# A change to a kernel

A Trainium2 kernel in raw Bass. Each change is traced through the code before it is run; then its result is given, and at the end why.

## The inputs

From the reference program:

~~~python
kernel_name = 'mk_gnn_resnorm_d2_gnn_r32_e8f6f0'
~~~

The reference program's inputs, by name, type and shape:

~~~text
x: float32 [512, 256]
src: int32 [16384]
dst: int32 [16384]
edge_attr_512: float32 [16384, 512]
L0_gnn_m0_w: float32 [512, 256]
L0_gnn_m0_b: float32 [256]
L0_gnn_m1_w: float32 [256, 256]
L0_gnn_m1_b: float32 [256]
L0_gnn_m2_w: float32 [256, 256]
L0_gnn_m2_b: float32 [256]
L0_gnn_d0_w: float32 [256, 1024]
L0_gnn_d0_b: float32 [1024]
L0_gnn_d1_w: float32 [1024, 1024]
L0_gnn_d1_b: float32 [1024]
L0_gnn_d2_w: float32 [1024, 256]
L0_gnn_d2_b: float32 [256]
L0_gnn_ln1_g: float32 [256]
L0_gnn_ln1_b: float32 [256]
L0_gnn_ln2_g: float32 [256]
L0_gnn_ln2_b: float32 [256]
L1_gnn_Wq: float32 [256, 256]
L1_gnn_Wk: float32 [256, 256]
L1_gnn_Wv: float32 [256, 256]
L1_gnn_O_w: float32 [256, 256]
L1_gnn_O_b: float32 [256]
L1_gnn_ln1_w: float32 [256]
L1_gnn_ln1_b: float32 [256]
L1_gnn_f1_w: float32 [256, 512]
L1_gnn_f1_b: float32 [512]
L1_gnn_f2_w: float32 [512, 256]
L1_gnn_f2_b: float32 [256]
L1_gnn_ln2_w: float32 [256]
L1_gnn_ln2_b: float32 [256]
L1_gnn_gru_w_ih: float32 [256, 768]
L1_gnn_gru_w_hh: float32 [256, 768]
L1_gnn_gru_b_ih: float32 [768]
L1_gnn_gru_b_hh: float32 [768]
~~~

## The kernel

This version passes the check below. Parts that the changes do not touch are left out, as marked.

~~~python
from contextlib import ExitStack
import concourse.bass as bass
from concourse import mybir
F32 = mybir.dt.float32
F32R = mybir.dt.float32r
BF16 = mybir.dt.bfloat16
FP16 = mybir.dt.float16
I32 = mybir.dt.int32
ALU = mybir.AluOpType
ACT = mybir.ActivationFunctionType
AX_X = mybir.AxisListType.X
P = 128
N = 512
H = 256
# ... lines 15 to 25 left out
NC = N // P
# ... lines 27 to 29 left out
SORT_BLOCKS = (4,) * 6 + (3,) * 2
SORTS = len(SORT_BLOCKS)
SORT_FIRST = tuple(sum(SORT_BLOCKS[:s]) for s in range(SORTS))
COLS_SORT = max(SORT_BLOCKS) * TB
TILES = COLS_SORT + NC - 1
CHUNK = 5
SORT_TILES = tuple(n * TB + NC - 1 for n in SORT_BLOCKS)
CHUNKS = [(s, c, min(CHUNK, SORT_TILES[s] - c * CHUNK)) for s in range(SORTS) for c in range(-(-SORT_TILES[s] // CHUNK))]
# ... lines 38 to 41 left out
COUNT_AFTER = (6, 13, 20, 26)
COUNTS = len(COUNT_AFTER) + 1
# ... lines 44 to 59 left out
def gnn_kernel(nc, x_rows_d, edges_d, src_d, dst_d, w0_d, w1_d, w2_d, m2b_d, cols_d, rows_d, d0_d, d1_d, d2_d,
               wqk_d, wv_d, wo_d, f1_d, f2_d, wih_d, whh_d, out_d):
    ctx = ExitStack()
    with ctx:
        mem = [ctx]
        def sb(name, shape, dt=F32):
            return mem[0].enter_context(nc.sbuf_tensor(name, shape, dt))
        def sem(name):
            return ctx.enter_context(nc.semaphore(name))
# ... lines 69 to 79 left out
        group_hot = sb("group_hot", [P, NC, SORTS, 2 * COLS_SORT - 1], BF16)
        before_me = sb("before_me", [P, P], BF16)
        all_ones = sb("all_ones", [P, P], BF16)
        group_n = sb("group_n", [P, NC, SORTS])
        group_i = sb("group_i", [P, NC, SORTS], I32)
        group_at = sb("group_at", [P, NC, SORTS])
        sort_row = sb("sort_row", [P, SORTS])
        group_row = sb("group_row", [P, NC, SORTS])
        tile_no = sb("tile_no", [P, SORTS, TB, CHUNK])
        tile_past = sb("tile_past", [P, 3, SORTS, TB, CHUNK])
        rank = sb("rank", [P, NC, SORTS, COLS_SORT])
        pad_place = sb("pad_place", [P, SORTS, PADS], I32)
        pad_no = sb("pad_no", [P, 1, SORTS, PADS])
        pad_row = sb("pad_row", [P, SORTS, PADS])
        pad_past = sb("pad_past", [P, PADS, SORTS, PADS])
        pad_n = sb("pad_n", [P, SORTS, PADS])
        before_n = sb("before_n", [P, PADS, SORTS])
        place_f = sb("place_f", [P, SORTS * COLS_SORT])
# ... lines 98 to 109 left out
        w_raw = sb("w_raw", [P, (KE + 2 * KH) * H])
        w_hi_mem = ExitStack()
        mem[0] = w_hi_mem
        w_hi = sb("w_hi", [P, (KE + 2 * KH) * H], F32R)
        w_hi_mem.close()
        mem[0] = edge_mem
        w_hi_free = sb("w_hi_free", [P, (KE + 2 * KH) * H], I32)
        w_lo = sb("w_lo", [P, (KE + 2 * KH) * H], F32R)
        m2b = sb("m2b", [P, H])
        x_raw_mem = ExitStack()
        mem[0] = x_raw_mem
        x_raw = sb("x_raw", [P, 2, KE, BLK])
        x_raw_mem.close()
        mem[0] = edge_mem
        x_free = sb("x_free", [P, 2, KE, BLK], F32R)
        x_hi = sb("x_hi", [P, 2, KE, BLK], F32R)
        x_lo = sb("x_lo", [P, 2, KE, BLK], F32R)
        m_out = sb("m_out", [P, KH, BLK])
        m0_hi = sb("m0_hi", [P, KH, BLK], F32R)
        m0_lo = sb("m0_lo", [P, KH, BLK], F32R)
        m1_hi = sb("m1_hi", [P, KH, BLK], F32R)
        m1_lo = sb("m1_lo", [P, KH, BLK], F32R)
# ... lines 132 to 141 stand in the diff
        no_weight = sb("no_weight", [P, P], FP16)
        tile_group = sb("tile_group", [P, SORTS, TB, CHUNK], I32)
# ... lines 144 to 149 stand in the diff
        direct_hi = [flat(x_free, 0)[:, 0:HALF_X], flat(x_hi, 1)[:, 0:HALF_X]]
        direct_lo = [flat(x_free, 0)[:, HALF_X:], flat(x_hi, 1)[:, HALF_X:]]
        direct_hi, direct_lo = ([x.rearrange("p (t n) -> p t n", t=TB) for x in xs] for xs in (direct_hi, direct_lo))
        part, part_late = w_raw[:, 2 * N:3 * N].bitcast(I32), w_hi_free[:, 0:N]
        edge_mem.close()
        node_mem = ExitStack()
        mem[0] = node_mem
        rows = sb("rows", [P, NROWS])
        res = sb("res", [P, NC, H])
        hat = sb("hat", [P, NC, H])
        stats = sb("stats", [P, NC, 6])
        mean_var = sb("mean_var", [P, NC, 2])
        norm_cols = sb("norm_cols", [P, 3, NC])
        rstd, var_eps, minus_half = (norm_cols[:, i] for i in range(3))
        skip = sb("skip", [P, NC, H])
        xp = sb("xp", [P, NC, H])
        act_T = sb("act_T", [P, KH, N])
        bias_sum = sb("bias_sum", [P, 2, H])
        w_ih = sb("w_ih", [P, KH, 3 * H])
        w_hh = sb("w_hh", [P, KH, 3 * H])
        node_mlp_mem = ExitStack()
        mem[0] = node_mlp_mem
# ... lines 172 to 187 left out
        wo = sb("wo", [P, KH, H])
        f1_w = sb("f1_w", [P, KH, 2 * H])
        f2_w = sb("f2_w", [P, 4, H])
        qk_rows = sb("qk_rows", [P, NC, 2 * H])
        v_rows = sb("v_rows", [P, NC, H])
        cand = sb("cand", [P, NC, H])
        prod01 = sb("prod01", [P, 2, HEADS * HEADS * DH])
        probs = sb("probs", [P, NC, HEADS, HEADS])
        top = sb("top", [P, NC * HEADS])
        total = sb("total", [P, NC * HEADS])
        x1 = sb("x1", [P, NC, H])
        h_rows = sb("h_rows", [P, NC, H])
        f1_T = sb("f1_T", [P, 4, N])
        wqk_turned = sb("wqk_turned", [P, KH, 2 * H])
        wv_turned = sb("wv_turned", [P, KH, H])
        b_hi_lo = sb("b_hi_lo", [P, 4 * H], F32R)
        two_ones = sb("two_ones", [P, P], F32R)
        prod = (prod01[:, 0], prod01[:, 1], prod2[:], f1_T[:].rearrange("p k n -> p (k n)"))
        rz = prod01[:, 0].rearrange("p (c n) -> p c n", c=NC)
        one_less_z = prod01[:, 1, 0:NC * H].rearrange("p (c f) -> p c f", c=NC)
        kept = prod01[:, 1, NC * H:].rearrange("p (c f) -> p c f", c=NC)
        second_mem.close()
# ... lines 210 to 218 stand in the diff
        D1_BANK = (4, 5, 2, 3)
        GRU_BANKS = (0, 4, 6, 0)
        NODE_HALF = (range(0, NC // 2), range(NC // 2, NC))
        NH = N // 2
        HALF = (slice(0, NH), slice(NH, N))
        def col(name, i):
            at, _ = COLS[name]
            return cols[:, at + i:at + i + 1]
        def span(name):
            at, size = ROWS[name]
            return at, at + size
        def row(name, lo=0, n=None):
            at, size = ROWS[name]
            return rows[:, at + lo:at + lo + (n or size)]
        def product_rows(c):
            return ps[:, 4 + c, 0:H]
        def sum_rows(c):
            return group_sum[:, c]
        def turned_bank(half, k):
            return ps[:, 2 + half, k * NH:(k + 1) * NH]
        def row_half(r):
            return r.rearrange("p (a f) -> p a f", a=1).to_broadcast([P, NC // 2, H])
        def bias_row(i):
            return bias_sum[:, i]
        def row_all(name):
            return row(name).rearrange("p (a f) -> p a f", a=1).to_broadcast([P, NC, H])
        x_loaded = [sem("x_loaded0"), sem("x_loaded1")]
        x0_loaded = [sem("x0_loaded0"), sem("x0_loaded1")]
        w_loaded = [sem(f"w_loaded{g}") for g in range(4)]
        m2b_loaded, idx_loaded = sem("m2b_loaded"), sem("idx_loaded")
        cols_loaded, early_loaded, rows_loaded = sem("cols_loaded"), sem("early_loaded"), sem("rows_loaded")
        d1_loaded = sem("d1_loaded")
        d2_loaded, second_loaded = sem("d2_loaded"), sem("second_loaded")
        consts = sem("consts")
        ident_zero, ident_ready = sem("ident_zero"), sem("ident_ready")
        w_hi_done, w_split = sem("w_hi_done"), sem("w_split")
        idx_step, group_ready, ranked = sem("idx_step"), sem("group_ready"), sem("ranked")
        placed, pads_placed = sem("placed"), sem("pads_placed")
        x_hi_done, x_lo_done = sem("x_hi_done"), sem("x_lo_done")
        l0_done, l1_done, l2_done = sem("l0_done"), sem("l1_done"), sem("l2_done")
        gelu0, gelu1, gelu2 = sem("gelu0"), sem("gelu1"), sem("gelu2")
        gelu0_hi, gelu1_hi = sem("gelu0_hi"), sem("gelu1_hi")
        lo0_done, lo1_done = sem("lo0_done"), sem("lo1_done")
        m2_biased, ids_in = sem("m2_biased"), sem("ids_in")
        padded = [sem(f"padded{s}") for s in range(SORTS)]
        scattered = [sem("scattered0"), sem("scattered1")]
# ... lines 265 to 272 stand in the diff
        gelu_out, gelu_split = sem("gelu_out"), sem("gelu_split")
        d1w_hi_done, d1w_split = sem("d1w_hi_done"), sem("d1w_split")
        d2w_hi_done, d2w_split = sem("d2w_hi_done"), sem("d2w_split")
        qkv_done, qkv_out = sem("qkv_done"), sem("qkv_out")
        scores_ready, exp_done = sem("scores_ready"), sem("exp_done")
        prod_ready, prod_summed = sem("prod_ready"), sem("prod_summed")
        x1_out, x1_ready, gathered = sem("x1_out"), sem("x1_ready"), sem("gathered")
        rz_weights = sem("rz_weights")
        wqk_ready, wv_ready = sem("wqk_ready"), sem("wv_ready")
        bias_sums, b_hi_done, b_split = sem("bias_sums"), sem("b_hi_done"), sem("b_split")
        o_done, f1_done, f1_relu, f2_done = sem("o_done"), sem("f1_done"), sem("f1_relu"), sem("f2_done")
        gru_loaded, rz_done = sem("gru_loaded"), sem("rz_done")
        gru_done, rz_sig = sem("gru_done"), sem("rz_sig")
        cand_ready, cand_tanh = sem("cand_ready"), sem("cand_tanh")
        out_ready, out_stored = sem("out_ready"), sem("out_stored")
        dve_step = sem("dve_step")
        var_ready, rstd_ready, halves = sem("var_ready"), sem("rstd_ready"), sem("halves")
        W = [slice(g * KH * H, (g + 1) * KH * H) for g in range(4)]
        K_HALF = (slice(0, KE // 2), slice(KE // 2, KE))
        block = ctx.enter_context(nc.Block())
        def wait(eng, s, value):
            if not isinstance(value, int) or value > 0:
                eng.wait_ge(s, value)
        LAG_PREP, LAG_SUM = 5, 6
        FIRST_PADS = 3
        COUNTS_OUT_AT = tuple(q + LAG_SUM + 1 for q in COUNT_AFTER[:-1])
# ... lines 299 to 304 left out
        def place_of(b, t):
            sort = max(s for s in range(SORTS) if SORT_FIRST[s] <= b)
            return sort * COLS_SORT + (b - SORT_FIRST[sort]) * TB + t
        @block.sync
        def _(sp):
# ... lines 310 to 312 left out
            def reload(q):
# ... lines 314 to 321 left out
                at = (sort * TILES + CHUNK * c) * P
# ... lines 323 to 332 left out
            for b in range(NBLK):
                if b + 3 < NBLK:
                    load_x(b + 3)
                if b == NBLK - 6:
                    sp.dma_start(x_rows[:].rearrange("p c f -> p (c f)"), x_rows_d).then_inc(early_loaded, 16)
                    sp.dma_start(d0_w[:].rearrange("p a b -> p (a b)"), d0_d).then_inc(early_loaded, 16)
                    for s in range(SORTS):
# ... lines 340 to 351 left out
            sp.wait_ge(count_step, 1 + 4 * COUNTS)
# ... lines 353 to 362 left out
        def _(pool):
# ... lines 364 to 366 left out
            pool.memset(all_ones[:], 1.0).then_inc(ident_zero, 1)
# ... lines 368 to 370 left out
            pool.affine_select(out=before_me[:], in_=all_ones[:], compare_op=ALU.is_gt, fill=0.0, base=0,
# ... lines 372 to 374 left out
            pool.iota(sort_row[:], [[TILES * P, SORTS]], base=0, channel_multiplier=0,
                      allow_small_or_imprecise_dtypes=True)
            pool.iota(pad_no[:], [[0, 1], [0, SORTS], [P, PADS]], base=0, channel_multiplier=1,
                      allow_small_or_imprecise_dtypes=True)
            pool.iota(pad_row[:], [[TILES * P, SORTS], [P, PADS]], base=0, channel_multiplier=1,
                      allow_small_or_imprecise_dtypes=True)
            pool.iota(tile_no[:], [[0, SORTS], [CHUNK, TB], [1, CHUNK]], base=0, channel_multiplier=0,
                      allow_small_or_imprecise_dtypes=True).then_inc(consts, 1)
            pool.memset(count[:], 0.0).then_inc(count_step, 1)
            for b in range(DIRECT[0]):
# ... lines 385 to 391 left out
                for i in range(max(2 * (b - FIRST_PADS), 0), min(2 * (b - FIRST_PADS) + 2, PADS * SORTS)):
# ... lines 393 to 411 left out
            inverse_std(NODE_HALF[0])
            inverse_std(NODE_HALF[1])
# ... lines 414 to 416 left out
            for half in range(2):
                inverse_std(NODE_HALF[half])
                inverse_std(NODE_HALF[half])
            for _ in ("o", "f2"):
                for half in range(2):
                    inverse_std(NODE_HALF[half])
# ... lines 423 to 425 left out
        def _(act):
# ... lines 427 to 430 left out
            def round_x(b):
                for h in range(2):
# ... lines 433 to 435 left out
                    nc.scalar.activation(x_hi[:, b % 2, K_HALF[h]], x_raw[:, b % 2, K_HALF[h]],
                                         ACT.Copy).then_inc(x_hi_done, 1)
            def gelu(done, out_hi, bank, bias, rest_done, rests, hi_signal, signal, b, m):
                act.wait_ge(done, 2 * b + m + 1)
                nc.scalar.activation(out_hi[:, m], ps[:, bank], ACT.Gelu, bias=col(bias, m)).then_inc(hi_signal, 1)
                wait(act, rest_done, rests)
                nc.scalar.activation(m_out[:, m], ps[:, bank], ACT.Gelu, bias=col(bias, m)).then_inc(signal, 1)
# ... lines 443 to 446 left out
            def gelu_2(b, h):
                act.wait_ge(m2_biased, 2 * b + h + 1)
                if h == 0:
                    wait(act, scattered[b % 2], 64 * (b // 2))
                two = slice(2 * h, 2 * h + 2)
                rows_in = m2_in[:, h].rearrange("p (t f) -> p t f", t=2)
                last = nc.scalar.activation(m2[:, b % 2, two, 0:H], rows_in, ACT.Gelu)
                if b in DIRECT:
                    i = DIRECT.index(b)
                    act.wait_ge(x_lo_done, 2 * DIRECT[0] + 2)
                    act.wait_ge(l0_done, 2 * b + 2)
                    last = nc.scalar.activation(direct_hi[i][:, two], rows_in, ACT.Gelu)
                last.then_inc(gelu2, 1)
            def round_sorted(q):
                _, _, n = CHUNKS[q]
                act.wait_ge(reloaded[q % 2], 16 * (q // 2 + 1))
                wait(act, sorted_summed, q - 1)
                nc.scalar.activation(sorted_hi[:, q % 2, 0:n], sorted_raw[:, q % 2, 0:n, 0:H],
                                     ACT.Copy).then_inc(sorted_hi_done, 1)
            def counts_out(s):
                if s < COUNTS - 2:
                    act.wait_ge(sorted_summed, COUNT_AFTER[s] + 1)
                else:
                    act.wait_ge(direct_summed, s - COUNTS + 3)
                if s < COUNTS - 1:
# ... lines 472 to 478 stand in the diff
                if g < 2:
                    act.wait_ge(x0_loaded[g], 16)
                    nc.scalar.activation(x_hi[:, 0, K_HALF[g]], x_raw[:, 0, K_HALF[g]], ACT.Copy).then_inc(x_hi_done, 1)
            act.wait_ge(cols_loaded, 16)
            round_x(1)
            gelu_0(0, 0)
            gelu_0(0, 1)
            round_x(2)
# ... lines 487 to 492 stand in the diff
                if b >= LAG_PREP:
                    round_sorted(b - LAG_PREP)
                gelu_2(b, 0)
                gelu_2(b, 1)
                gelu_0(b + 1, 1)
                if b + 3 < NBLK:
                    round_x(b + 3)
            round_sorted(NQ - 4)
            gelu_1(NBLK - 1, 0)
            gelu_1(NBLK - 1, 1)
# ... lines 503 to 508 stand in the diff
            turned = [0]
            def affine(half, scale, bias):
                turned[0] += 1
                act.wait_ge(hat_turned, turned[0])
                for k in range(KH):
                    out, src = act_T[:, k, HALF[half]], turned_bank(half, k)
                    if scale:
                        nc.scalar.activation(out, src, ACT.Identity, bias=col(bias, k),
                                             scale=col(scale, k)).then_inc(act_ready, 1)
                    else:
                        nc.scalar.activation(out, src, ACT.Copy).then_inc(act_ready, 1)
            def round_d1w(m):
                if m >= 2:
                    act.wait_ge(d1_done, m - 1)
                nc.scalar.activation(d1w_hi[:, m % 2], d1_w[:, :, m * P:(m + 1) * P], ACT.Copy).then_inc(d1w_hi_done, 1)
            def gelu_split_out(i, out, bias, hi):
                if i >= 4:
                    act.wait_ge(gelu_split, i - 3)
                nc.scalar.activation(d_T[:, i % 4, 0:hi.shape[-1]], out, ACT.Gelu, bias=bias)
                nc.scalar.activation(hi, out, ACT.Gelu, bias=bias).then_inc(gelu_out, 1)
            act.wait_ge(early_loaded, 48)
            affine(0, "ln1_g", "ln1_b")
            counts_out(COUNTS - 1)
            for i in range(2 * KD):
# ... lines 533 to 539 left out
                gelu_split_out(i, ps[:, D0_BANK[m % 4], 0:NH], col("d0_b", m), d0_hi[:, m, HALF[half]])
            for m in range(KD):
                act.wait_ge(d1_done, m + 1)
                gelu_split_out(2 * KD + m, ps[:, D1_BANK[m % 4]], col("d1_b", m), d1_hi[:, m])
                if m + 2 < KD:
                    round_d1w(m + 2)
                if m in (3, 4):
                    act.wait_ge(d2_loaded, 16)
                    ks = slice((m - 3) * 4, (m - 3) * 4 + 4)
                    nc.scalar.activation(d2w_hi[:, ks], d2_w[:, ks], ACT.Copy).then_inc(d2w_hi_done, 1)
            act.wait_ge(bias_sums, 5)
            for out, at in ((b_hi_lo[0:33, 0:3 * H], span("b_ih")), (b_hi_lo[0:33, 3 * H:], (span("b_hh")[0] + 2 * H, span("b_hh")[1]))):
                nc.scalar.activation(out, rows[0:33, slice(*at)], ACT.Copy).then_inc(b_hi_done, 1)
            def qkv(c):
                act.wait_ge(qkv_done, c + 1)
                nc.scalar.activation(qk_rows[:, c], ps[:, c % 2], ACT.Copy).then_inc(qkv_out, 1)
                nc.scalar.activation(v_rows[:, c], ps[:, 4 + c % 2, 0:H], ACT.Copy).then_inc(qkv_out, 1)
            act.wait_ge(second_loaded, SECOND)
            act.wait_ge(d2_done, NC)
            nc.scalar.activation(wqk_turned[:].rearrange("p k (t d h) -> p (k t) d h", t=2, h=HEADS),
                                 wqk[:].rearrange("p k (t h d) -> p (k t) d h", t=2, h=HEADS),
                                 ACT.Copy).then_inc(wqk_ready, 1)
            def exponential(c, at):
                act.wait_ge(scores_ready, at)
                nc.scalar.activation(probs[:, c], probs[:, c], ACT.Exp, scale=float(DH) ** -0.5).then_inc(exp_done, 1)
            def sums_out(c, at):
                act.wait_ge(prod_summed, at)
                nc.scalar.activation(x1[:, c], ps[:, OUT_BANK[c], 0:H], ACT.Copy).then_inc(x1_out, 1)
            affine(0, None, None)
            nc.scalar.activation(top[:, 0:1], cols[:, 0:1], ACT.Exp, scale=0.0)
            qkv(0)
            qkv(1)
            nc.scalar.activation(wv_turned[:].rearrange("p k (d g) -> p k d g", g=HEADS),
                                 wv[:].rearrange("p k (g d) -> p k d g", g=HEADS), ACT.Copy).then_inc(wv_ready, 1)
# ... lines 574 to 585 left out
            for half in range(2):
                affine(half, "t_ln1_w", "t_ln1_b")
                for pair in range(2):
                    act.wait_ge(f1_done, 2 * half + pair + 1)
                    for m in (2 * pair, 2 * pair + 1):
                        nc.scalar.activation(f1_T[:, m, HALF[half]], ps[:, pair, (m % 2) * NH:(m % 2 + 1) * NH], ACT.Relu,
                                             bias=col("f1_b", m)).then_inc(f1_relu, 1)
            affine(0, "t_ln2_w", "t_ln2_b")
            for c in range(NC):
                act.wait_ge(rz_done, c + 1)
                nc.scalar.activation(rz[:, c], ps[:, GRU_BANKS[c]], ACT.Sigmoid)
                nc.scalar.activation(one_less_z[:, c], ps[:, GRU_BANKS[c], H:2 * H], ACT.Sigmoid,
                                     scale=-1.0).then_inc(rz_sig, 1)
# ... lines 599 to 603 left out
        def _(dve):
# ... lines 605 to 619 left out
            GROUP, LOCAL, FAR, NEAR = range(4)
            def group_edges():
                dve.wait_ge(idx_loaded, 32)
                idx(nc.vector.tensor_scalar(part_i[:, GROUP], src_i[:], 7, None, ALU.logical_shift_right))
                idx(nc.vector.tensor_scalar(part_i[:, LOCAL], src_i[:], P - 1, None, ALU.bitwise_and))
                idx(nc.vector.tensor_scalar(part_i[:, FAR], dst_i[:], 8, None, ALU.logical_shift_right))
                idx(nc.vector.tensor_scalar(part_i[:, NEAR], dst_i[:], 2 * P - 1, None, ALU.bitwise_and))
                dve.wait_ge(consts, 1)
                idx_wait()
                for size in sorted(set(SORT_BLOCKS), reverse=True):
                    sorts = [s for s in range(SORTS) if SORT_BLOCKS[s] == size]
                    first, past = SORT_FIRST[sorts[0]] * TB, (SORT_FIRST[sorts[-1]] + size) * TB
                    groups = part_i[:, GROUP, first:past].rearrange("p (s c) -> p s c", c=size * TB)
                    for g in range(NC):
                        last = nc.vector.tensor_scalar(
                            group_hot[:, g, sorts[0]:sorts[-1] + 1, COLS_SORT - 1:COLS_SORT - 1 + size * TB], groups, float(g),
                            None, ALU.is_equal)
                last.then_inc(group_ready, 1)
                idx(nc.vector.tensor_copy(direct_src[:], src_i[:, DIRECT[0] * TB:]))
                idx(nc.vector.tensor_copy(iota[:], iota_i[:]))
                idx(nc.vector.tensor_copy(edge_id[:, :, 0], part_i[:, LOCAL]))
                idx(nc.vector.tensor_copy(edge_id[:, :, 1], part_i[:, NEAR]))
# ... lines 642 to 648 stand in the diff
                idx_wait()
                idx(nc.vector.tensor_scalar(group_i[:], group_n[:], float(P - 1), None, ALU.add))
                idx_wait()
                idx(nc.vector.tensor_scalar(group_i[:], group_i[:], 7, None, ALU.logical_shift_right))
                idx_wait()
                idx(nc.vector.tensor_scalar(group_at[:, 0], group_i[:, 0], 0.0, None, ALU.mult))
                idx(nc.vector.tensor_copy(group_at[:, 1], group_i[:, 0]))
                idx_wait()
                for g in (2, 3):
                    idx(nc.vector.tensor_tensor(group_at[:, g], group_at[:, g - 1], group_i[:, g - 1], ALU.add))
                    idx_wait()
                row_s = sort_row[:].rearrange("p (a s) -> p a s", a=1).to_broadcast([P, NC, SORTS])
                idx(nc.vector.scalar_tensor_tensor(group_row[:], group_at[:], float(P), row_s, ALU.mult, ALU.add))
                idx_wait()
            def group_tiles():
                one = slice(0, 1)
                for g in (1, 2, 3):
                    at = group_at[one, g].rearrange("p (s a b) -> p s a b", a=1, b=1).to_broadcast([1, SORTS, TB, CHUNK])
                    idx(nc.vector.tensor_tensor(tile_past[one, g - 1], tile_no[one], at, ALU.is_ge))
                idx_wait()
                idx(nc.vector.tensor_tensor(tile_past[one, 0], tile_past[one, 0], tile_past[one, 1], ALU.add))
# ... lines 670 to 676 stand in the diff
                idx(nc.vector.tensor_tensor(rank[:], rank[:], group_hot[:, :, :, COLS_SORT - 1:], ALU.mult))
                idx_wait()
                idx(nc.vector.tensor_reduce(place_f[:], rank[:].rearrange("p g s c -> p (s c) g"), AX_X, ALU.add))
                idx_wait()
                nc.vector.tensor_copy(place[:], place_f[:]).then_inc(placed, 1)
            def pad_rows():
                idx(nc.vector.tensor_copy(before_n[:, 0], group_n[:, 0]))
                idx_wait()
                for g in range(1, PADS):
                    idx(nc.vector.tensor_tensor(before_n[:, g], before_n[:, g - 1], group_n[:, g], ALU.add))
                    idx_wait()
                idx(nc.vector.scalar_tensor_tensor(before_n[:], group_at[:, 1:], float(P), before_n[:], ALU.mult, ALU.subtract))
                idx_wait()
                each = [P, PADS, SORTS, PADS]
                limit = before_n[:].rearrange("p g (s a) -> p g s a", a=1).to_broadcast(each)
                rows_in = group_n[:, 1:].rearrange("p g (s a) -> p g s a", a=1).to_broadcast(each)
                idx(nc.vector.tensor_tensor(pad_past[:], pad_no[:].to_broadcast(each), limit, ALU.is_ge))
                idx(nc.vector.tensor_tensor(pad_row[:], pad_row[:],
                                            group_n[:, 0].rearrange("p (s a) -> p s a", a=1).to_broadcast([P, SORTS, PADS]),
                                            ALU.add))
                idx_wait()
                idx(nc.vector.tensor_tensor(pad_past[:], pad_past[:], rows_in, ALU.mult))
# ... lines 699 to 709 left out
            def biased(b, h):
# ... lines 711 to 713 left out
                nc.vector.tensor_tensor(m2_in[:, h].rearrange("p (t f) -> p t f", t=2),
                                        ps[:, (bank_y(b), 0)[h]].rearrange("p (t f) -> p t f", t=2),
# ... lines 716 to 723 left out
            def hot_dst(q, t):
                _, _, n = CHUNKS[q]
                if t < n:
                    near, unit = (sorted_raw[:, q % 2, t, H + i:H + i + 1] for i in (1, 2))
                    nc.vector.tensor_scalar(pack_hot[:, q % 2, t], iota[:, 0:2 * P], near, unit, ALU.is_equal, ALU.mult)
            def rest_sorted(q):
                _, _, n = CHUNKS[q]
                dve.wait_ge(sorted_hi_done, q + 1)
                nc.vector.tensor_tensor(sorted_lo[:, q % 2, 0:n], sorted_raw[:, q % 2, 0:n, 0:H],
                                        sorted_hi[:, q % 2, 0:n].bitcast(F32), ALU.subtract).then_inc(sorted_ready, 1)
# ... lines 734 to 739 left out
            def rest_direct(b, h):
                i, two = DIRECT.index(b), slice(2 * h, 2 * h + 2)
# ... lines 742 to 744 left out
            def add_counts(s, r, far):
                dve.wait_ge(count_out, 2 * s + r + 1)
                dve.wait_ge(count_step, 1 + 4 * s + 2 * r + far)
                source = packed if s < COUNTS - 1 else packed_last
                field = part if s < COUNTS - 2 else part_late
# ... lines 750 to 754 left out
                into = count[:, 2 * r:2 * r + 2, far * H:(far + 1) * H]
                nc.vector.tensor_tensor(into, into, field.rearrange("p (g n) -> p g n", g=2), ALU.add).then_inc(count_step, 1)
# ... lines 757 to 768 left out
            for b in range(NBLK - 1):
# ... lines 770 to 775 left out
                for s, first in enumerate(COUNTS_OUT_AT):
# ... lines 777 to 796 left out
                if q >= 0:
                    for t in range(2, CHUNK):
# ... lines 799 to 801 left out
                if HOTS_AT <= b < HOTS_AT + len(DIRECT) * TB:
                    if b == HOTS_AT:
                        for s in range(SORTS):
                            dve.wait_ge(padded[s], 16 * PADS)
                    direct_hots(*divmod(b - HOTS_AT, TB))
            def prepare(q):
                hot_src(q)
                for t in range(CHUNK):
# ... lines 810 to 853 left out
            def norm(half, done, product, add):
                sums_and_stats(NODE_HALF[half], done, product, add)
                moments(NODE_HALF[half])
                hats_written(half, lambda c: normed(res, hat, c))
            hats = [0]
            def hats_written(half, one):
                for c in NODE_HALF[half]:
                    one(c).then_inc(hat_ready, 1)
                hats[0] += len(NODE_HALF[half])
            def rows_after(half, weight, bias, add, hat_count):
                dve.wait_ge(hat_ready, hat_count)
                cs = slice(2 * half, 2 * half + 2)
                out = skip if add else h_rows
                link(nc.vector.tensor_tensor(out[:, cs], hat[:, cs], row_half(row(weight)), ALU.mult))
                nc.vector.tensor_tensor(out[:, cs], out[:, cs], row_half(add if add else row(bias)), ALU.add).then_inc(skip_ready, 1)
                skips[0] += 1
            skips = [0]
            def rest_d1w(m):
                dve.wait_ge(d1w_hi_done, m + 1)
                nc.vector.tensor_tensor(d1w_lo[:, m % 2], d1_w[:, :, m * P:(m + 1) * P], d1w_hi[:, m % 2].bitcast(F32),
                                        ALU.subtract).then_inc(d1w_split, 1)
            def rest_gelu(i, n, hi, lo):
                dve.wait_ge(gelu_out, i + 1)
                nc.vector.tensor_tensor(lo, d_T[:, i % 4, 0:n], hi.bitcast(F32), ALU.subtract).then_inc(gelu_split, 1)
            dve.wait_ge(direct_summed, 1)
            dve.wait_ge(early_loaded, 48)
            for half in range(2):
                written = []
                dve.wait_ge(group_summed, 2 * half + 2)
                for c in NODE_HALF[half]:
                    written.append(step(nc.vector.scalar_tensor_tensor(res[:, c], sum_rows(c), 1.0 / 30.0, x_rows[:, c],
                                                                       ALU.mult, ALU.add)))
# ... lines 886 to 891 stand in the diff
            for i in range(2 * KD):
                half, m = divmod(i, KD)
                rest_gelu(i, NH, d0_hi[:, m, HALF[half]], d0_lo[:, m, HALF[half]])
                if i in (10, 12):
                    rest_d1w(i // 12)
                if i in (3, 5, 7, 13):
                    piece = (3, 5, 7, 13).index(i)
                    add_counts(COUNTS - 2, piece // 2, piece % 2)
            for m in range(KD):
                rest_gelu(2 * KD + m, N, d1_hi[:, m], d1_lo[:, m])
                if m + 2 < KD:
                    rest_d1w(m + 2)
                if m < 2:
                    for far in range(2):
                        add_counts(COUNTS - 1, m, far)
                if m == 5:
                    dve.wait_ge(rows_loaded, 16)
                    dve.wait_ge(bias_sums, 4)
                    for half in range(2):
                        rows_after(half, "ln1_g", None, bias_row(0), hats[0])
                    link(nc.vector.tensor_tensor(x_rows[:], x_rows[:], row_all("ln2_b"), ALU.add))
                    ih, hh = (rows[0:33, at:at + 2 * H] for at in (span("b_ih")[0], span("b_hh")[0]))
                    nc.vector.tensor_tensor(ih, ih, hh, ALU.add).then_inc(bias_sums, 1)
# ... lines 915 to 944 left out
            sums_and_stats(NODE_HALF[0], d2_done, product_rows, skip)
            moments(NODE_HALF[0])
            between_norms(NODE_HALF[0])
            moments(NODE_HALF[0])
            hats_written(0, lambda c: normed(res, xp, c))
            sums_and_stats(NODE_HALF[1], d2_done, product_rows, skip)
            moments(NODE_HALF[1])
            between_norms(NODE_HALF[1])
# ... lines 953 to 960 left out
            def scores(c, at):
                dve.wait_ge(prod_summed, at)
                part_sums = ps[:, SCORE_BANK[c], 0:H].rearrange("p (d r) -> p r d", d=4)
# ... lines 964 to 983 left out
            moments(NODE_HALF[1])
# ... lines 985 to 1034 left out
            def candidate_in(c):
                dve.wait_ge(gru_done, c + 1)
                bank = GRU_BANKS[c] + 1
                link(nc.vector.tensor_tensor(cand[:, c], ps[:, bank, H:2 * H], rz[:, c, 0:H], ALU.mult))
                nc.vector.tensor_tensor(cand[:, c], cand[:, c], ps[:, bank, 0:H], ALU.add).then_inc(cand_ready, 1)
# ... lines 1040 to 1057 left out
        def _(pe):
# ... lines 1059 to 1063 left out
            def layer_0(b, m):
                out = ps[:, (1, bank_x(b - 1))[m]]
# ... lines 1066 to 1074 left out
            def layer_1(b):
# ... lines 1076 to 1079 left out
                for k in range(KH):
                    pe.wait_ge(gelu0_hi, 2 * b + k + 1)
                    for m in range(KH):
                        out = ps[:, (0, bank_x(b))[m]]
                        nc.tensor.matmul(out, w(1, k, m, w_hi), m0_hi[:, k], start=(k == 0), stop=False, skip_group_check=True)
                        nc.tensor.matmul(out, w(1, k, m, w_lo), m0_hi[:, k], start=False, stop=False, skip_group_check=True)
                    pe.wait_ge(lo0_done, 2 * b + k + 1)
                    for m in range(KH):
                        out = ps[:, (0, bank_x(b))[m]]
                        last = nc.tensor.matmul(out, w(1, k, m, w_hi), m0_lo[:, k], start=False, stop=(k == KH - 1),
                                                skip_group_check=True)
                        if k == KH - 1:
                            last.then_inc(l1_done, 1)
            def layer_2(b):
                if b == 0:
                    pe.wait_ge(w_split, 4)
                for k in range(KH):
                    pe.wait_ge(gelu1_hi, 2 * b + k + 1)
                    at = (KE + KH + k) * H
                    for t in range(TB):
                        e = slice(t * P, (t + 1) * P)
                        out = ps[:, (bank_y(b), 0)[t // 2], (t % 2) * H:(t % 2 + 1) * H]
                        if k == 0 and t == 2:
                            pe.wait_ge(gelu1, 2 * b + 1)
                        for part in (w_hi, w_lo):
                            nc.tensor.matmul(out, m1_hi[:, k, e], part[:, at:at + H], stop=False, skip_group_check=True,
                                             start=(k == 0 and part is w_hi and t % 2 == 0))
                    pe.wait_ge(lo1_done, 2 * b + k + 1)
                    for t in range(TB):
                        e = slice(t * P, (t + 1) * P)
                        out = ps[:, (bank_y(b), 0)[t // 2], (t % 2) * H:(t % 2 + 1) * H]
                        last = nc.tensor.matmul(out, m1_lo[:, k, e], w_hi[:, at:at + H], start=False, stop=(k == KH - 1),
                                                skip_group_check=True)
                        if k == KH - 1 and t % 2:
                            last.then_inc(l2_done, 1)
            def rank_edges():
# ... lines 1116 to 1124 stand in the diff
            def clear(bank):
                nc.tensor.matmul(ps[:, bank], no_weight[:], iota[:], start=True, stop=True, skip_group_check=True)
            def groups_of(q):
                sort, c, n = CHUNKS[q]
                _, groups = nc.values_load_multi_w_load_instructions(
                    tile_group[0:1, sort, c, 0:n], engines=[mybir.EngineType.PE], min_val=0, max_val=NC - 1)
                return groups
            def sum_sorted(q, groups=None):
# ... lines 1133 to 1155 stand in the diff
                i = DIRECT.index(b)
                for g in range(NC):
                    for t in range(TB):
                        if g == 0:
                            pe.wait_ge(direct_hot_done, i * TB + t + 1)
                        if g == 0 and t % 2 == 0:
                            pe.wait_ge(direct_split, 2 * i + t // 2 + 1)
                        hot = direct_hot[:, i, t, g * P:(g + 1) * P]
                        nc.tensor.matmul(group_sum[:, g], hot, direct_hi[i][:, t], start=False, stop=False, skip_group_check=True)
                        nc.tensor.matmul(group_sum[:, g], hot, direct_lo[i][:, t], start=False, stop=True, skip_group_check=True)
                        last = nc.tensor.matmul(group_cnt[:, g], hot, direct_pack[:, i, t], start=False, stop=True,
                                                skip_group_check=True)
                    if b == DIRECT[-1]:
                        last.then_inc(group_summed, 1)
                nc.tensor.matmul(ps[:, 1, 0:P], no_weight[:], iota[:, 0:P], start=True, stop=True).then_inc(direct_summed, 1)
            def keep_warm(products, bank):
                for _ in range(products):
                    nc.tensor.matmul(ps[:, bank, 0:P], ident[:], ident[:], start=True, stop=True)
            pe.wait_ge(ident_ready, 1)
            keep_warm(16, 0)
            layer_0(0, 0)
            layer_0(0, 1)
# ... lines 1178 to 1199 left out
            def turn_rows(src, half):
                for i, c in enumerate(NODE_HALF[half]):
# ... lines 1202 to 1214 left out
            def to_rows(lhs, chunks, weights, half, done):
                for c in NODE_HALF[half]:
# ... lines 1217 to 1222 left out
            for i in range(2 * KD):
# ... lines 1224 to 1228 left out
                if i == 2:
                    pe.wait_ge(count_out, 2 * COUNTS)
                if i >= 4:
                    pe.wait_ge(gelu_out, i - 3)
                to_columns(d0_w, KH, m, act_T, half, ps[:, D0_BANK[m % 4], 0:NH]).then_inc(d0_done, 1)
            for m in range(KD):
# ... lines 1235 to 1237 left out
                for k in range(KD):
# ... lines 1239 to 1241 left out
                    for i, (a, b) in enumerate(ops):
                        last = nc.tensor.matmul(ps[:, D1_BANK[m % 4]], a, b, start=(k == 0 and i == 0),
# ... lines 1244 to 1261 left out
            def qkv(c):
# ... lines 1263 to 1268 left out
                for bank, weights, width in ((c % 2, qk_w, 2 * H), (4 + c % 2, v_w, H)):
                    for k in range(KH):
                        last = nc.tensor.matmul(ps[:, bank, 0:width], act_T[:, k, c * P:(c + 1) * P], weights[:, k],
# ... lines 1272 to 1274 left out
            def add_up(c, bank):
                sums[0] += 1
                pe.wait_ge(prod_ready, sums[0])
                for j in range(HEADS):
                    last = nc.tensor.matmul(ps[:, bank, 0:H], ident[:], prod[c][:, j * H:(j + 1) * H],
# ... lines 1280 to 1302 left out
            pe.wait_ge(count_step, 1 + 4 * COUNTS)
# ... lines 1304 to 1311 left out
            for half in range(2):
                pe.wait_ge(act_ready, turned[half])
                for pair in range(2):
                    for m in (2 * pair, 2 * pair + 1):
                        last = to_columns(f1_w, KH, m, act_T, half, ps[:, pair, (m % 2) * NH:(m % 2 + 1) * NH])
                    last.then_inc(f1_done, 1)
                for c in NODE_HALF[half]:
# ... lines 1319 to 1322 left out
                    for k in range(4):
                        if c == NODE_HALF[half][0]:
# ... lines 1325 to 1330 left out
            def gate_biases(c):
                if GRU_BANKS[c] in GRU_BANKS[:c]:
                    first = GRU_BANKS.index(GRU_BANKS[c])
                    pe.wait_ge(rz_sig, first + 1)
                    pe.wait_ge(cand_ready, first + 1)
                for i, at in ((0, 0), (1, 2 * H)):
                    nc.tensor.matmul(ps[:, GRU_BANKS[c] + i], two_ones[0:33], b_hi_lo[0:33, at:at + 2 * H], start=True,
                                     stop=False, skip_group_check=True)
            def gates(c):
                pe.wait_ge(act_ready, turned_gru[c // 2])
                bank = GRU_BANKS[c]
                for k in range(KH):
                    last = nc.tensor.matmul(ps[:, bank], act_T[:, k, c * P:(c + 1) * P], w_ih[:, k, 0:2 * H], start=False,
                                            stop=(k == KH - 1), skip_group_check=True)
                last.then_inc(rz_done, 1)
                for at, wn in ((0, w_ih), (H, w_hh)):
                    for k in range(KH):
                        last = nc.tensor.matmul(ps[:, bank + 1, at:at + H], act_T[:, k, c * P:(c + 1) * P],
                                                wn[:, k, 2 * H:3 * H], start=False, stop=(k == KH - 1),
                                                skip_group_check=True)
# ... lines 1351 to 1395 left out
~~~

## The check

Each version is built for the chip and then run in the instruction-level simulator with its race detector on. The run must end, and the outputs must be finite and agree with the reference within bounds. A version can fail by a data race, a semaphore race, a deadlock, NaN or inf, wrong values, a read of memory that it has not written, or a refusal by the build. The simulator fills memory that was never written with NaN and refuses most reads of bytes that still belong to an earlier tile.

## Change 1, to the kernel above

~~~diff
--- before.py
+++ after.py
@@ -132,10 +132,9 @@
         m2_in = sb("m2_in", [P, 2, 2 * H])
         m2 = sb("m2", [P, 2, TB, ROW])
         sorted_raw = sb("sorted_raw", [P, 2, CHUNK, ROW])
-        sorted_hi = sb("sorted_hi", [P, 2, CHUNK, H], F32R)
+        hi_pack = sb("hi_pack", [P, 2, CHUNK, H + 2 * P], F32R)
         sorted_lo = sb("sorted_lo", [P, 2, CHUNK, H], F32R)
         src_hot = sb("src_hot", [P, 2, CHUNK, P], F32R)
-        pack_hot = sb("pack_hot", [P, 2, CHUNK, 2 * P], F32R)
         iota = sb("iota", [P, N], FP16)
         no_edge = sb("no_edge", [P, ROW])
         edge_id = sb("edge_id", [P, E // P, ROW - H])
@@ -144,6 +143,7 @@
         place = sb("place", [P, SORTS * COLS_SORT], I32)
         direct_src = sb("direct_src", [P, len(DIRECT) * TB])
         packed, packed_last = (w_raw[:, at:at + 2 * N].bitcast(I32).rearrange("p (r n) -> p r n", r=2) for at in (0, 2 * N))
+        sorted_hi, pack_hot = hi_pack[:, :, :, 0:H], hi_pack[:, :, :, H:]
         def flat(x, par):
             return x[:, par].rearrange("p k e -> p (k e)")
         HALF_X = KE * BLK // 2
@@ -210,9 +210,9 @@
         node_mem.close()
         mem[0] = ctx
         ps = ctx.enter_context(nc.psum_tensor("ps", [P, 8, 512], F32))
-        SUM, CNT = 4, 6
-        group_sum = ps[:, SUM:SUM + 2].rearrange("p b (h f) -> p (b h) f", h=2)
-        group_cnt = ps[:, CNT:CNT + 2].rearrange("p b (h n) -> p (b h) n", h=2)
+        SUM, RANK = 4, 6
+        group_both = ps[:, SUM:SUM + NC]
+        group_sum, group_cnt = group_both[:, :, 0:H], group_both[:, :, H:]
         sorted_d = nc.dram_tensor("sorted_rows", (SORTS * TILES * P, ROW), F32, kind="Internal").ap()
         SCORE_BANK, OUT_BANK = (2, 6, 2), (3, 1, 0)
         D0_BANK = (0, 1, 6, 7)
@@ -265,8 +265,8 @@
         reloaded = [sem("reloaded0"), sem("reloaded1")]
         sorted_hi_done, sorted_ready, sorted_summed = sem("sorted_hi_done"), sem("sorted_ready"), sem("sorted_summed")
         direct_split, direct_hot_done, direct_summed = sem("direct_split"), sem("direct_hot_done"), sem("direct_summed")
-        group_summed = sem("group_summed")
-        count_out, count_step = sem("count_out"), sem("count_step")
+        group_summed, sums_read = sem("group_summed"), sem("sums_read")
+        count_out, count_step, count_zero = sem("count_out"), sem("count_step"), sem("count_zero")
         hat_ready, hat_turned, act_ready = sem("hat_ready"), sem("hat_turned"), sem("act_ready")
         skip_ready = sem("skip_ready")
         d0_done, d1_done, d2_done = sem("d0_done"), sem("d1_done"), sem("d2_done")
@@ -472,7 +472,15 @@
                     wait(act, count_step, 1 + 4 * s)
                 into = packed if s < COUNTS - 1 else packed_last
                 for r in range(2):
-                    nc.scalar.activation(into[:, r], ps[:, CNT + r], ACT.Copy).then_inc(count_out, 1)
+                    if s == COUNTS - 1 and r:
+                        act.wait_ge(sums_read, 1)
+                    nc.scalar.activation(into[:, r].rearrange("p (g n) -> p g n", g=2), group_cnt[:, 2 * r:2 * r + 2],
+                                         ACT.Copy).then_inc(count_out, 1)
+            def counts_zero(s):
+                act.wait_ge(count_out, 2 * s + 2)
+                for r in range(2):
+                    fields = group_cnt[:, 2 * r:2 * r + 2]
+                    nc.scalar.activation(fields, fields, ACT.Copy, scale=0.0).then_inc(count_zero, 1)
             for g, ws in enumerate(W):
                 act.wait_ge(w_loaded[g], 16)
                 nc.scalar.activation(w_hi[:, ws], w_raw[:, ws], ACT.Copy).then_inc(w_hi_done, 1)
@@ -487,6 +495,7 @@
             for b in range(NBLK - 1):
                 if b in COUNTS_OUT_AT:
                     counts_out(COUNTS_OUT_AT.index(b))
+                    counts_zero(COUNTS_OUT_AT.index(b))
                 gelu_1(b, 0)
                 gelu_1(b, 1)
                 gelu_0(b + 1, 0)
@@ -503,6 +512,7 @@
             round_sorted(NQ - 3)
             round_sorted(NQ - 2)
             counts_out(COUNTS - 2)
+            counts_zero(COUNTS - 2)
             gelu_2(NBLK - 1, 0)
             round_sorted(NQ - 1)
             gelu_2(NBLK - 1, 1)
@@ -642,7 +652,7 @@
                 idx(nc.vector.tensor_scalar(edge_id[:, :, 2], part_i[:, FAR], float((1 << PACK_BITS) - 1), 1.0, ALU.mult,
                                             ALU.add))
             def count_groups():
-                totals = ps[:, CNT].rearrange("p (g s c) -> p g s c", g=NC, s=SORTS)
+                totals = ps[:, RANK].rearrange("p (g s c) -> p g s c", g=NC, s=SORTS)
                 dve.wait_ge(ranked, 1)
                 dve.wait_ge(consts, 2)
                 idx(nc.vector.tensor_reduce(group_n[:], totals, AX_X, ALU.add))
@@ -670,7 +680,7 @@
                 idx_wait()
                 idx(nc.vector.tensor_tensor(tile_group[one], tile_past[one, 0], tile_past[one, 2], ALU.add))
             def place_edges():
-                ranks = ps[:, CNT + 1].rearrange("p (g s c) -> p g s c", g=NC, s=SORTS)
+                ranks = ps[:, RANK + 1].rearrange("p (g s c) -> p g s c", g=NC, s=SORTS)
                 first = group_row[:].rearrange("p g (s a) -> p g s a", a=1).to_broadcast([P, NC, SORTS, COLS_SORT])
                 idx(nc.vector.tensor_tensor(rank[:], ranks, first, ALU.add))
                 idx_wait()
@@ -886,6 +896,8 @@
                 for c, at in zip(NODE_HALF[half], written):
                     dve.wait_ge(dve_step, at)
                     last = nc.vector.bn_stats(stats[:, c], res[:, c])
+                    if c == NODE_HALF[1][0]:
+                        last.then_inc(sums_read, 1)
                 link(last)
                 moments(NODE_HALF[half])
                 hats_written(half, lambda c: normed(res, hat, c))
@@ -1116,9 +1128,9 @@
                 pe.wait_ge(group_ready, 1)
                 flat = group_hot[:].rearrange("p g s c -> p (g s) c")
                 own = flat[:, :, COLS_SORT - 1:]
-                nc.tensor.matmul(ps[:, CNT], all_ones[:], own, start=True, stop=True)
+                nc.tensor.matmul(ps[:, RANK], all_ones[:], own, start=True, stop=True)
                 for d in range(COLS_SORT):
-                    last = nc.tensor.matmul(ps[:, CNT + 1], all_ones[:] if d else before_me[:],
+                    last = nc.tensor.matmul(ps[:, RANK + 1], all_ones[:] if d else before_me[:],
                                             flat[:, :, COLS_SORT - 1 - d:2 * COLS_SORT - 1 - d], start=(d == 0),
                                             stop=(d == COLS_SORT - 1))
                 last.then_inc(ranked, 1)
@@ -1133,23 +1145,18 @@
                 sort, c, n = CHUNKS[q]
                 if q == 0:
                     pe.wait_ge(pads_placed, 1)
-                    clear(SUM)
-                    clear(SUM + 1)
-                if q == 0 or q - 1 in COUNT_AFTER:
-                    if q:
-                        pe.wait_ge(count_out, 2 * COUNT_AFTER.index(q - 1) + 2)
-                    clear(CNT)
-                    clear(CNT + 1)
+                    for g in range(NC):
+                        clear(SUM + g)
+                if q - 1 in COUNT_AFTER:
+                    pe.wait_ge(count_zero, 2 * COUNT_AFTER.index(q - 1) + 2)
                 groups = groups or groups_of(q)
                 pe.wait_ge(sorted_ready, q + 1)
                 for t in range(n):
                     g = bass.ds(groups[t], 1)
                     hot = src_hot[:, q % 2, t]
-                    nc.tensor.matmul(group_sum[:, g], hot, sorted_hi[:, q % 2, t], start=False, stop=False,
+                    nc.tensor.matmul(group_both[:, g], hot, hi_pack[:, q % 2, t], start=False, stop=False,
                                      skip_group_check=True)
-                    nc.tensor.matmul(group_sum[:, g], hot, sorted_lo[:, q % 2, t], start=False, stop=True,
-                                     skip_group_check=True)
-                    last = nc.tensor.matmul(group_cnt[:, g], hot, pack_hot[:, q % 2, t], start=False, stop=True,
+                    last = nc.tensor.matmul(group_sum[:, g], hot, sorted_lo[:, q % 2, t], start=False, stop=True,
                                             skip_group_check=True)
                 last.then_inc(sorted_summed, 1)
             def sum_direct(b):
~~~

### Trace

1. Hunks in order.
 - SBUF: `sorted_hi` and `pack_hot` merge into `hi_pack` [P, 2, CHUNK, 512]; both names become slices of it.
 - PSUM: `group_both` covers banks 4 to 7, one group per bank. Sums are in columns 0:256 and counts in 256:512. `RANK` = 6 replaces `CNT` for the ranking.
 - Semaphores: `sums_read` and `count_zero` are new.
 - `counts_out`: reads two banks per piece, and its last piece waits on `sums_read`.
 - `counts_zero` is new: ScalarE multiplies the count fields by 0.0 in place. It is called after snapshots 0 to 3.
 - `count_groups`, `place_edges`, `rank_edges`: renamed bank constant.
 - Residual loop on VectorE: `bn_stats` for c == 2 increments `sums_read`.
 - `sum_sorted`: clears four banks at q == 0, later waits on `count_zero`, and uses one 512-column product plus the low product.

2. SBUF size. `sorted_hi` took 2*5*256*4 = 10240 bytes per partition and `pack_hot` the same. `hi_pack` takes 2*5*512*4 = 20480, so there is no growth. `sorted_lo` and `src_hot` move up by 10240 bytes inside the edge region. Node buffers overlie that region, and some of the loads that fill them are in left-out lines, so their waits cannot be matched to the new offsets. The overall extent is unchanged.

3. Who writes `hi_pack` before PE reads it? Columns 0:256 come from `round_sorted`, which increments `sorted_hi_done`. Columns 256:512 come from `hot_dst` through the `pack_hot` slice. PE waits `pe.wait_ge(sorted_ready, q + 1)`, and `rest_sorted` increments that after `dve.wait_ge(sorted_hi_done, q + 1)`. The old code used the same single wait for its high and pack products, all issued after it, so the merged product reads nothing earlier than before.
 Reuse: for q = 2, ScalarE waits `sorted_summed` >= 1, which is chunk 0. The increment is now on the last low product, and matmuls complete in program order, so the wide product has also finished. Closed.

4. Is the wide product legal? `hi_pack[:, q % 2, t]` is 512 fp32r columns. The output `group_both[:, g]` is [P, 1, 512] fp32, 2048 bytes starting at a bank boundary for g = 0..3, so it is exactly one bank. The 512-wide fp32r moving operand already appears in `layer_1`. The dynamic slice is the same kind as before, with a step of 512. The low product lands in columns 0:256 of the same bank. Values match: sum = hot*hi + hot*lo, count = hot*pack.

5. Written bits. At q == 0, `clear(SUM + g)` multiplies `no_weight` by the 512 columns of `iota` with start=True in banks 4, 5, 6 and 7. Every bit is set and every value is zero, given the zero weights the old clears relied on. No later start=True reaches these banks during accumulation: `sum_direct` uses start=False and its marker product targets bank 1. Could clearing now wipe the sums that share a bank with the counts? The per-snapshot clears are gone, and zeroing is done by ScalarE. The Trainium skill's PSUM page says ScalarE writes neither set nor clear the bits and that zero is the seed safe in either bit state. The next product therefore gives 0 + value or just value. Columns 0:256 are not written by `counts_zero`.

6. Ranking leftovers. `rank_edges` uses banks 6 and 7 as before. The clears follow `pe.wait_ge(pads_placed, 1)`, and the four banks cleared are the same four as before. The VectorE reads of `totals` and `ranks` name the same banks 6 and 7. Closed.

7. Snapshot handshake, s = 0: ScalarE waits `sorted_summed` >= 7, copies banks 4-5 then 6-7, and `count_out` reaches 2. `counts_zero(0)` waits for 2 and raises `count_zero` to 2. PE at q = 7 has q-1 = 6 in `COUNT_AFTER` and waits for 2 before any product. Middle, s = 2: `COUNTS_OUT_AT` = 20 + 7 = 27, and PE at q = 21 waits for 6. Last, s = 3: the snapshot waits `direct_summed` >= 1, zeroing waits `count_out` >= 8, and q = 27 waits `count_zero` >= 8. The old q = 27 waited `count_out` >= 8 at the same point, so the wait graph gains only one ScalarE step with no dependency beyond `count_out`. No cycle appears.
 Before, PE could not enter the chunk's products until the same snapshot was over, so ScalarE and PE are apart in all four banks.

8. Operands of the copy and zero. `into[:, r]` is 512 int32 split as 2 by 256, and the source is [P, 2, 256] with a 512-element step. Piece r holds groups 2r and 2r+1, matching `count[:, 2 * r:2 * r + 2, ...]` in `add_counts`. The zero writes fp32 to PSUM, a legal ScalarE write. It computes func(scale * in + bias) on finite counts, so it gives 0. Its WAR with the snapshot is ordered by `act.wait_ge(count_out, 2 * s + 2)`.

9. Last snapshot against the sum reads. Counts and sums now share banks, and the PSUM page says even two reads on one bank and quadrant collide. Does ScalarE meet VectorE in banks 4-5? `counts_out(COUNTS - 1)` comes after `affine(0, "ln1_g", "ln1_b")`, which waits `hat_turned` >= 1. That turning needs the half-0 hats, which come after the reads of c = 0 and 1. Ordered.
 Banks 6-7: piece r = 1 waits `sums_read` >= 1. The increment is on `bn_stats` for c = 2, but c = 3 is also read from bank 7. Is that read covered? The loop issues both `scalar_tensor_tensor` instructions before any `bn_stats`. The VectorE page says the next operation does not start until the pipe empties, and the queue is strict FIFO, so the c = 3 read has ended before this `bn_stats` completes. The DRAIN warning there concerns visibility of written data, whereas this hazard is a finished read. `group_ready` likewise signals only the last of several VectorE instructions. Closed.

10. PE overwriting sums 2 and 3: `D0_BANK` contains 6 and 7. At i == 2 PE waits `count_out` >= 2 * COUNTS = 10. The tenth increment is piece r = 1 of s = 4, behind `sums_read`, so writes to bank 6 (i = 2) and bank 7 (i = 3) follow all sum reads. Products i = 0, 1 use banks 0, 1, and `turned_bank` uses 2, 3. D1 banks 4, 5 come later.

11. Deadlock through `sums_read`? The half-1 reads need `group_summed` >= 4 from the last direct block and `early_loaded`. Before that, VectorE needs the half-0 moments from GpSimd. None of the printed waits needs `count_out` 10 or i = 2. ScalarE can wait safely.

12. Direct block: with g outermost, `group_summed` >= 2 means banks 4 and 5 are finished while PE works in 6 and 7. The sum reads of half 0 therefore do not touch a bank PE is writing. For half 1, `group_summed` >= 4 covers banks 6 and 7.

13. Does the missing stop flag on sorted count columns matter? The wide product has stop=False and the low product, with stop=True, covers only 0:256. The skill says `last_mm` has no observable effect and a synchronised mid-group read is allowed; `skip_group_check=True` is on the product.

14. No printed line fails. The riskiest access is the last count read of banks 6-7 beside VectorE's sum reads; `act.wait_ge(sums_read, 1)` closes it. Residual risk is in left-out code: warm-up products, load waits over shifted buffers, and the builder's handling of the Copy scale. The forecast is a pass.

Verdict before the run: it passes the check (chance of passing: 84 in 100).

### Result

The version passed the check. It also gave the right result on a Trainium2 chip.

## Why change 1 passed

A near version failed with a data race:

~~~text
PsumBankConflict: PSUM bank conflict (core 0): Activation READ(ps) and the earlier DVE READ(ps) both use PSUM bank 6, partitions 0-31, and nothing orders them: the earlier instruction is DVE instruction #561 and engine Activation is only synchronized with DVE instructions through #560.
[cut]
~~~

From that version to this one:

~~~diff
--- before.py
+++ after.py
@@ -266,5 +266,5 @@
         sorted_hi_done, sorted_ready, sorted_summed = sem("sorted_hi_done"), sem("sorted_ready"), sem("sorted_summed")
         direct_split, direct_hot_done, direct_summed = sem("direct_split"), sem("direct_hot_done"), sem("direct_summed")
-        group_summed = sem("group_summed")
+        group_summed, sums_read = sem("group_summed"), sem("sums_read")
         count_out, count_step, count_zero = sem("count_out"), sem("count_step"), sem("count_zero")
         hat_ready, hat_turned, act_ready = sem("hat_ready"), sem("hat_turned"), sem("act_ready")
@@ -473,4 +473,6 @@
                 into = packed if s < COUNTS - 1 else packed_last
                 for r in range(2):
+                    if s == COUNTS - 1 and r:
+                        act.wait_ge(sums_read, 1)
                     nc.scalar.activation(into[:, r].rearrange("p (g n) -> p g n", g=2), group_cnt[:, 2 * r:2 * r + 2],
                                          ACT.Copy).then_inc(count_out, 1)
@@ -895,4 +897,6 @@
                     dve.wait_ge(dve_step, at)
                     last = nc.vector.bn_stats(stats[:, c], res[:, c])
+                    if c == NODE_HALF[1][0]:
+                        last.then_inc(sums_read, 1)
                 link(last)
                 moments(NODE_HALF[half])
~~~

Counts and sums now share banks: `group_both` puts each group's sums in columns 0:256 and its counts in 256:512 of one of banks 4 to 7. The last snapshot on ScalarE can therefore meet VectorE's residual reads of the sums. Before the change, counts sat alone in banks 6 and 7 and sums in banks 4 and 5, which kept these readers apart.

`counts_out(COUNTS - 1)` follows `affine(0, "ln1_g", "ln1_b")`, which needs the half-0 hats, so piece 0 in banks 4 and 5 comes after the reads of chunks 0 and 1. Nothing in that chain covers chunks 2 and 3. `act.wait_ge(sums_read, 1)` before piece 1 covers them: the increment sits on the `bn_stats` of chunk 2, behind both `scalar_tensor_tensor` reads in VectorE's in-order queue, with `dve.wait_ge(dve_step, at)` before it.

The near version lacks the semaphore, its wait and its increment. The message reports two reads of bank 6, with ScalarE synchronized only through VectorE #560 and the conflicting read at #561. The pair is likely the piece 1 copy and the chunk 2 sum read. The deciding rule is in the message and the Trainium skill's PSUM page: two engines on one bank and quadrant must be ordered, even for two reads at different columns.

The trace in hindsight. The forecast was right. Step 9 decided it: it found the shared-bank reads, saw that half 0 was already ordered, and closed banks 6-7 with `sums_read`, the edge the near version lacks. Its claim that the chunk 3 read has ended leans on the DRAIN sentence and omits the VectorE page's caveat that an operation that is not held starts earlier; strict queue order remains, and both the check and the chip run agree. Steps 2 and 11 rested partly on left-out lines, as did step 5's claim about other start=True writes, since `bank_x` and `bank_y` are not printed. The pass settles the doubts in step 14 for the check; the chip's right result supports them there.

To carry over. When a change packs data read by different engines into one PSUM bank, list every pair of readers of that bank, reads against reads included, and find the wait that orders each pair, even where their columns are disjoint.
